# A change to a kernel

A Trainium2 kernel in Tile. Each change is traced through the code before it is run; then its result is given, and at the end why.

## The inputs

From the reference program:

~~~python
kernel_name = 'mk_gnn_preln_d1_gnn_r8_674e66'
~~~

The reference program's inputs, by name, type and shape:

~~~text
x: float32 [6250, 128]
src: int32 [200000]
dst: int32 [200000]
edge_attr_4: float32 [200000, 4]
L0_gnn_t_emb: float32 [512]
L0_gnn_c1_w1: float32 [260, 128]
L0_gnn_c1_b1: float32 [128]
L0_gnn_c1_g: float32 [128]
L0_gnn_c1_bt: float32 [128]
L0_gnn_c1_w2: float32 [128, 128]
L0_gnn_c1_b2: float32 [128]
L0_gnn_c2_w1: float32 [260, 128]
L0_gnn_c2_b1: float32 [128]
L0_gnn_c2_g: float32 [128]
L0_gnn_c2_bt: float32 [128]
L0_gnn_c2_w2: float32 [128, 128]
L0_gnn_c2_b2: float32 [128]
L0_gnn_tm_w: float32 [512, 128]
L0_gnn_tm_b: float32 [128]
L0_gnn_n1_g: float32 [128]
L0_gnn_n1_b: float32 [128]
L0_gnn_n2_g: float32 [128]
L0_gnn_n2_b: float32 [128]
L0_gnn_qw: float32 [128, 128]
L0_gnn_qb: float32 [128]
L0_gnn_kw: float32 [128, 128]
L0_gnn_kb: float32 [128]
L0_gnn_vw: float32 [128, 128]
L0_gnn_vb: float32 [128]
L0_gnn_ew: float32 [4, 8]
L0_gnn_eb: float32 [8]
L0_gnn_ow: float32 [128, 128]
L0_gnn_ob: float32 [128]
L0_gnn_an_g: float32 [128]
L0_gnn_an_b: float32 [128]
~~~

## The kernel

This version passes the check below. Parts that the changes do not touch are left out, as marked.

~~~python
from contextlib import ExitStack
import concourse.bass as bass
import concourse.tile as tile
from concourse import mybir, bass_isa
from concourse.masks import make_identity
from concourse._compat import with_exitstack
FP = mybir.dt.float32
BF = mybir.dt.bfloat16
I32 = mybir.dt.int32
AF = mybir.ActivationFunctionType
ALU = mybir.AluOpType
AX = mybir.AxisListType
DVE = mybir.EngineType.DVE
SP = mybir.EngineType.SP
ORDERED = (DVE, SP, mybir.EngineType.Activation, mybir.EngineType.PE)
STOP = object()
PSUM = bass.MemoryType.PSUM
DRAM = bass.MemoryType.DRAM
P = 128
D = 128
H = 8
HD = 16
NT = 1
CH = NT * P
TPC = 8
EPC = TPC * P
G = 8
GC = 2
BN = 4
LG = 2
WN = 96
RN = 92
SOON = 24
TAILS = [6, 5, 4, 3]
BY_ACT = 26
KE = 5
KW = WN + KE
DB = D + H
PITCH = D + 4
VK = H * (HD + 1)
KV = 2 * D
EPS = 1e-5
BIG = 1e30
PAD_DST = 1 << 20
@with_exitstack
def kernel_body(ctx: ExitStack, tc: tile.TileContext, x, src, dst, eat, w, out):
    nc = tc.nc
    N = x.shape[0]
    EI = src.shape[1]
    NCH = -(-EI // TPC)
    EW = NCH * TPC
    NW = -(-N // P)
    FULL = N // P
    TAIL = N - FULL * P
    const = ctx.enter_context(tc.tile_pool(name="const", bufs=1))
    tab = ctx.enter_context(tc.tile_pool(name="tab", bufs=1))
    dram = ctx.enter_context(tc.tile_pool(name="dram", bufs=1, space=DRAM))
    gpc = ctx.enter_context(ExitStack())
    GB = 4
    gp_conv = gpc.enter_context(tc.tile_pool(name="gpc", bufs=GB))
    hpc = gpc.enter_context(tc.tile_pool(name="hpc", bufs=1))
    h0 = hpc.tile([P, NW, D], FP, name="h0")
    def by_chunk(t):
        return t.rearrange("p (c t) -> p c t", t=TPC)
    def by_quarter(op, n):
        q = -(-n // 4)
        for a in range(0, n, q):
            op(slice(a, min(a + q, n)))
    ident = const.tile([P, P], FP, name="ident")
    make_identity(nc, ident)
    iota_i = hpc.tile([P, P], I32, name="iota_i")
    nc.gpsimd.iota(iota_i, pattern=[[1, P]], base=0, channel_multiplier=0)
    iota_pi = const.tile([P, 1], I32, name="iota_pi")
    nc.gpsimd.iota(iota_pi, pattern=[[1, 1]], base=0, channel_multiplier=1)
    iota_j = const.tile([P, P], FP, name="iota_j")
    iota_p = const.tile([P, 1], FP, name="iota_p")
    eps_t = const.tile([P, 1], FP, name="eps_t")
# ... lines 78 to 80 left out
    minus_p = const.tile([P, 1], FP, name="minus_p")
    nc.vector.tensor_scalar(minus_p, iota_p, -1.0, None, ALU.mult)
    src_i = const.tile([P, EW], I32, name="src_i")
    wab = {i: hpc.tile([P, 2 * D], FP, name=f"wab_{i}") for i in (1, 2)}
    def load_wab(i):
        for j in range(2):
            nc.sync.dma_start(out=wab[i][:, j * D:(j + 1) * D], in_=w[f"c{i}_w1"][j * D:(j + 1) * D, :])
    def centre(pool, t, n):
        mean = pool.tile([P, 2 * H], FP, name="mean")
        np_ = t.shape[0]
        nc.vector.tensor_reduce(mean[:np_, :n], t.rearrange("p (g c) -> p g c", c=HD), AX.X, ALU.add)
        nc.vector.scalar_tensor_tensor(
            t.rearrange("p (g c) -> p g c", c=HD), mean[:np_, :n, None].to_broadcast([np_, n, HD]),
            -1.0 / HD, t.rearrange("p (g c) -> p g c", c=HD), ALU.mult, ALU.add)
    rows = {}
    def load_row(queue, name):
        v = w[name]
        rows[name] = (const if name in ("ob", "an_g", "an_b") else hpc).tile([P, D], FP, name=f"r_{name}")
        queue.dma_start(
            out=rows[name], in_=bass.AP(tensor=v.tensor, offset=v.offset, ap=[[0, P], [1, D]]))
    def attribute_rows(pool, i):
        t = pool.tile([5, D], FP, name="wcb")
        nc.sync.dma_start(out=t[0:4, :], in_=w[f"c{i}_w1"][2 * D:2 * D + 4, :])
        nc.sync.dma_start(out=t[4:5, :], in_=w[f"c{i}_b1"][None, :])
        return t
    flat = tab.tile([P, (NW + 1) * VK], FP, name="flat")
    U = flat[:, :(NW + 1) * PITCH].rearrange("p (w c) -> p w c", c=PITCH)
    T = flat.rearrange("p (w h c) -> p w h c", h=H, c=HD + 1)
    cnt = tab.tile([P, 2, NW], FP, name="cnt")
    M = tab.tile([P, NW + 1, H], FP, name="M")
    kf = tab.tile([P, 1], FP, name="kf")
    h2_d = dram.tile([NW * P, D], FP, name="h2_d")
    a_d = {i: dram.tile([(NW + 1) * P, D], FP, name=f"a_d{i}") for i in (1, 2, 3)}
    b_d = {i: dram.tile([NW * P, D], FP, name=f"b_d{i}") for i in (1, 2)}
    kv_d = dram.tile([NW * P, KV], FP, name="kv_d")
    wc_d = {i: dram.tile([KE, D], FP, name=f"wc_d{i}") for i in (1, 2)}
    web_d = dram.tile([KE, DB], FP, name="web_d")
    dwl_d = dram.tile([P, EW], FP, name="dwl_d")
    dmod_d = dram.tile([P, EW], FP, name="dmod_d")
    rel_d = dram.tile([EW, P], FP, name="rel_d")
    nbs_d = dram.tile([NCH, H, EPC], BF, name="nbs_d")
    nbe_d = dram.tile([NCH, H, EPC], BF, name="nbe_d")
    dm0 = const.tile([P, EW], BF, name="dm0")
    ef = const.tile([P, EW], BF, name="ef")
    mask = const.tile([P, 2, NCH], FP, name="mask")
    nm2 = const.tile([P, 2, NCH], FP, name="nm2")
    lo_i = const.tile([P, NCH], I32, name="lo_i")
    w0_i = const.tile([P, NCH], I32, name="w0_i")
    w0_f = const.tile([P, NCH], FP, name="w0_f")
    trips_i = const.tile([1, NCH], I32, name="trips_i")
    nout_i = const.tile([1, 1], I32, name="nout_i")
    NWD = max(0, (NW - 8) // BN * BN)
    fix_i = {i: const.tile([1, 2], I32, name=f"fix_i{i}") for i in (1, 3)}
    def by_node(table_d, wi, m):
        return table_d[wi * P:(wi + m) * P, :].rearrange("(w p) c -> p w c", p=P)
    def to_rows(t, d_, scale, ps, sb, k, queue):
        m = min(4 * P, EW - k)
        full = m // P
# ... lines 139 to 153 left out
    with tc.tile_pool(name="node0", bufs=1) as np_, tc.tile_pool(name="prep", bufs=1) as pp, \
            tc.tile_pool(name="rot", bufs=3) as rt, tc.tile_pool(name="rows", bufs=2) as rp, \
            tc.tile_pool(name="ps_t", bufs=3, space=PSUM) as pst, \
            tc.tile_pool(name="ps_o", bufs=4, space=PSUM) as pso:
        A = h0
        if TAIL:
            nc.vector.memset(A[:, FULL, :], 0.0)
        d_i = pp.tile([P, EW], I32, name="d_i")
        prev_i = pp.tile([P, EW], I32, name="prev_i")
        step = 8
        def load_x(a, eng):
            b = min(a + step, FULL)
            if b > a:
                eng.dma_start(out=A[:, a:b, :], in_=x[a * P:b * P, :].rearrange("(w p) c -> p w c", p=P))
# ... lines 168 to 191 left out
        zeros = np_.tile([P, D], FP, name="zeros")
# ... lines 193 to 195 left out
        st0 = np_.tile([P, 3, NW], FP, name="st0")
        keep = {}
        for a in range(0, NW, 4):
# ... lines 199 to 204 left out
            sq = rt.tile([P, 4, D], FP, name="sq0")
# ... lines 206 to 211 left out
            tp = pst.tile([P, 4, P], FP, name="tp")
            for i in range(m):
                nc.tensor.transpose(tp[:, i, :], A[:, a + i, :], ident)
            tT = np_.tile([P, 4, P], FP, name=f"tT{a}")
            nc.scalar.copy(tT[:, :m, :], tp[:, :m, :])
            o = pso.tile([P, 4, P], FP, name="o")
            for i in range(m):
                nc.tensor.matmul(o[:, i, :], lhsT=tT[:, i, :], rhs=wab[1][:, D:], start=True, stop=True)
            b = rt.tile([P, 4, D], FP, name="b0")
# ... lines 221 to 223 left out
        d_f = pp.tile([P, EW], FP, name="d_f")
        nc.vector.tensor_copy(d_f, d_i)
        red = pp.tile([P, 2, NCH], FP, name="red")
        redm = pp.tile([P, 2, NCH], FP, name="redm")
        tmp = pp.tile([P, EW], FP, name="tmp")
        not_first = pp.tile([P, 1], FP, name="not_first")
# ... lines 230 to 237 left out
        for a, (m, tT) in keep.items():
            o = pso.tile([P, 4, P], FP, name="o")
            for i in range(m):
                nc.tensor.matmul(o[:, i, :], lhsT=tT[:, i, :], rhs=wab[1][:, :D], start=True, stop=True)
            b = rt.tile([P, 4, D], FP, name="a0")
            nc.scalar.copy(b[:, :m, :], o[:, :m, :])
            last = nc.sync.dma_start(out=by_node(a_d[1], a, m), in_=b[:, :m, :])
        low = pp.tile([P, NCH], FP, name="low")
        nc.vector.tensor_scalar(low, redm[:, 0, :], -1.0, None, ALU.mult)
        good = pp.tile([P, NCH], FP, name="good")
        nc.vector.tensor_scalar(good, redm[:, 1, :], 0.5, None, ALU.is_lt)
        rel = pp.tile([P, EW], FP, name="rel")
        main = pp.tile([P, EW], FP, name="main")
        def over(t, c):
            return t[:, c, None].to_broadcast([P, c.stop - c.start, TPC])
        def relative(c):
            r, m = by_chunk(rel)[:, c, :], by_chunk(main)[:, c, :]
            nc.vector.tensor_tensor(r, by_chunk(d_f)[:, c, :], over(low, c), ALU.subtract)
            nc.vector.scalar_tensor_tensor(m, r, float(RN), over(good, c), ALU.is_lt, ALU.mult)
            nc.vector.scalar_tensor_tensor(r, r, 1.0, m, ALU.add, ALU.mult)
            nc.vector.tensor_scalar(r, r, 1.0, None, ALU.subtract)
        by_quarter(relative, NCH)
        for k in range(0, EW, 4 * P):
            for _ in to_rows(rel, rel_d, 1.0, pst.tile([P, 4, P], FP, name="tp"),
                             rp.tile([P, 4, P], FP, name="sb"), k, nc.scalar):
# ... lines 263 to 266 left out
        lm_i = pp.tile([P, NCH], I32, name="lm_i")
        nc.vector.tensor_scalar(lm_i, lo_i, P - 1, None, ALU.bitwise_and)
        lm = pp.tile([P, NCH], FP, name="lm")
# ... lines 270 to 272 left out
        dm_i = pp.tile([P, EW], I32, name="dm_i")
# ... lines 274 to 278 left out
    NPK = 3
    pk = [const.tile([P, DB], FP, name=f"pk{j}") for j in range(NPK)]
    for t in pk:
        nc.vector.memset(t, 0.0)
    cols = {n: hpc.tile([P, 1], FP, name=f"k_{n}") for n in ("n1_g", "n1_b", "n2_g", "n2_b", "tm_b")}
    squares = {n: (const if n == "ow" else hpc).tile([P, D], FP, name=f"w_{n}") for n in ("c1_w2", "c2_w2", "ow")}
    qkv_t = hpc.tile([P, 3, D], FP, name="qkv_t")
    def spread(i):
        sizes, n = (TAILS[::-1], G) if i == 3 else ([GC] + [1] * 4, GC)
        rest, out = NCH, []
        while rest:
            out.insert(0, min(rest, sizes.pop(0) if sizes else n))
            rest -= out[0]
        return out
    def steps_of(i):
        ends, due, n = {}, {}, 0
        for m in spread(i):
            ends[n + m] = list(range(n, n + m))
            due.setdefault(n + m + (i == 3 or n < NCH - SOON), []).extend(ends[n + m])
            n += m
        waiting, todo, left = [], [], NCH
        while left:
            n = len(todo)
            waiting += due.get(n, ())
            steps = min([m for m in due if m > n], default=n + 1) - n
            k = -(-len(waiting) // steps)
            todo.append(waiting[:k])
            waiting = waiting[k:]
            left -= k
        return ends, todo
    def plan_batches(i):
        ends, todo = steps_of(i)
        out, done = [], 0
        for n, now in enumerate(todo):
            done += len(now)
            if n % 8 == (4 if i == 3 else 1) and n > (40 if i == 3 else 80) and n + 6 < NCH \
                    and (i == 3 or n + 5 in ends):
                out.append((n, max(done - 3, 0)))
        return out if NWD else []
    plans = {1: plan_batches(1), 3: plan_batches(3)}
    plans[2] = plans[1]
    at_i = {i: const.tile([1, max(len(plans[i]), 1)], I32, name=f"at_i{i}") for i in (1, 3)}
    for i in (1, 3):
        plans[i] = plan_batches(i)
    def deferred(dp, ps):
        def tiles(*names):
            return [dp.tile([P, EW], t, name=n) for n, t in names]
        i1, i2, f1, f2 = tiles(("i1", I32), ("i2", I32), ("f1", FP), ("f2", BF))
        def batches():
            later = dp.tile([1, NCH + 1], FP, name="later")
            zero = dp.tile([1, NCH], FP, name="zero")
            nc.vector.memset(zero, 0.0)
            nc.vector.memset(later[:, NCH:], float(NWD))
            nc.vector.tensor_tensor_scan(
                later[:, NCH - 1::-1], zero, w0_f[0:1, ::-1], float(NWD), ALU.add, ALU.min)
            yield
            nc.vector.memset(zero, float(BN))
            for i in (1, 3):
                p = plans[i]
                if not p:
                    nc.vector.memset(last[i], 0.0)
                    continue
                row = dp.tile([1, NCH], FP, name="brow")
                for j, (_, k) in enumerate(p):
                    nc.vector.tensor_copy(row[:, j:j + 1], later[:, k:k + 1])
                yield
                n = len(p)
                row2 = dp.tile([1, NCH], FP, name="brow2")
                nc.vector.tensor_tensor_scan(row2[:, :n], zero[:, :n], row[:, :n], 0.0, ALU.add, ALU.min)
                nc.vector.tensor_copy(last[i], row2[:, n - 1:n])
                nc.vector.tensor_scalar(row[:, :n], row2[:, :n], float(BN), 0.0, ALU.subtract, ALU.max)
                nc.vector.tensor_copy(at_i[i][:, :n], row[:, :n])
                yield
        def to_mend():
            for i in (1, 3):
                t = dp.tile([1, 2], FP, name="mend")
                q = dp.tile([1, 1], I32, name="mend_i")
                nc.vector.tensor_scalar(t[:, 0:1], last[i], -1.0, float(NWD + BN - 1), ALU.mult, ALU.add)
                nc.vector.tensor_copy(q, t[:, 0:1])
                nc.vector.tensor_scalar(q, q, BN.bit_length() - 1, None, ALU.arith_shift_right)
                nc.vector.tensor_copy(t[:, 0:1], q)
                nc.vector.tensor_scalar(t[:, 1:2], most, float(NWD // BN) / NCH, None, ALU.mult)
                nc.vector.tensor_tensor(t[:, 1:2], t[:, 0:1], t[:, 1:2], ALU.max)
                nc.vector.tensor_tensor(t[:, 0:1], t[:, 1:2], most, ALU.max)
                nc.vector.tensor_scalar(t[:, 0:1], t[:, 0:1], 1.0, None, ALU.min)
                nc.vector.tensor_copy(fix_i[i], t)
        last = {i: dp.tile([1, 1], FP, name=f"last{i}") for i in (1, 3)}
        most = dp.tile([1, 1], FP, name="most")
        red = dp.tile([P, NCH], FP, name="redd")
        is_end = dp.tile([P, 2], FP, name="is_end")
        row = dp.tile([1, 4, NCH], FP, name="row")
        hi_i = dp.tile([1, NCH], I32, name="hi_i")
        def bank():
            return ps.tile([P, 4, P], FP, name="nd", tag="nd")
        def as_row(t, to):
            for k in range(0, NCH, P):
                n = min(P, NCH - k)
                tp = bank()
                nc.tensor.transpose(tp[:n, 0, :], t[:, k:k + n], ident)
                yield
                col = dp.tile([P, 1], FP, name="col")
                nc.vector.tensor_reduce(col[:n], tp[:n, 0, :], AX.X, ALU.max)
                yield
                tp = bank()
                nc.tensor.transpose(tp[:1, 0, :n], col[:n], ident[:n, :n])
                yield
                nc.vector.tensor_copy(to[:, k:k + n], tp[:1, 0, :n])
                yield
        def in_rows(t, d_):
            for c in range(0, NCH, P):
                n = min(P, NCH - c)
                for a in range(0, TPC, 4):
                    tp = bank()
# ... lines 392 to 394 left out
                    sb = dp.tile([P, 4 * P], BF, name="sbd")
# ... lines 396 to 401 left out
        def weights():
# ... lines 403 to 413 left out
            web = dp.tile([5, DB], FP, name="web")
# ... lines 415 to 430 left out
        def time():
            TD = w["t_emb"].shape[0]
            KT = TD // P
            te = dp.tile([P, KT], FP, name="te")
            nc.sync.dma_start(out=te, in_=w["t_emb"].rearrange("(k p) -> p k", p=P))
            tmw = dp.tile([P, KT, D], FP, name="tmw")
# ... lines 437 to 444 left out
            teb = dp.tile([P, KE], FP, name="teb")
# ... lines 446 to 531 left out
    WHY = "a window of the table, by the prep above"
    def value(t, c, engine, top):
        return nc.values_load(t[0:1, c:c + 1] if isinstance(c, int) else t[0:1, bass.ds(c, 1)],
                              engines=[engine], min_val=0, max_val=top,
                              skip_runtime_bounds_check_because=WHY)
    class Numbers:
        def __init__(self, t, engine, top):
            self.t, self.engine, self.top, self.of = t, engine, top, {}
        def __getitem__(self, c):
            if c not in self.of:
                m = min(4, NCH - c)
                _, got = nc.values_load_multi_w_load_instructions(
                    self.t[0:1, c:c + m], engines=[self.engine], min_val=0, max_val=self.top,
                    skip_runtime_bounds_check_because=WHY)
                self.of = dict(zip(range(c, c + m), got))
            return self.of[c]
    class Chunk:
        oh = pe = v = None
    def load_group(c, pools):
        n = min(LG, NCH - c)
        m = min(n * TPC, EI - c * TPC)
        t = pools["ohT"].tile([P, LG, EPC], FP, name="ohT")
        f = t.rearrange("p c e -> p (c e)")
        nc.sync.dma_start(
            out=f[:WN, :m * P],
            in_=rel_d[c * TPC:c * TPC + m, :].rearrange("t p -> (t p)")[None, :].to_broadcast([WN, m * P]))
        nc.sync.dma_start(out=f[WN:KW, :m * P], in_=eat[:, c * EPC:c * EPC + m * P])
        pools[c // LG] = t
# ... lines 560 to 563 left out
        at = slice(c * TPC, c * TPC + k.nt)
# ... lines 565 to 575 left out
    def compared(k):
        nc.scalar.activation(k.ohT[:WN, :], k.ohT[:WN, :], AF.Square, bias=minus_p[:WN])
        nc.scalar.activation(k.ohT[:WN, :], k.ohT[:WN, :], AF.Relu, bias=1.0, scale=-4.0)
    class Ring:
        def __init__(self, name, bufs):
            self.name, self.bufs = name, bufs
            sem = lambda n: [tc.alloc_semaphore(f"{name}_{n}"), 0]
            self.first = [sem(f"f{j}") for j in range(bufs)]
            self.rest = [sem(f"r{t}") for t in range(1, TPC - 1)]
        def mark(self, h, c, t, last):
            key = f"{self.name}_{c}"
            if t == last:
# ... lines 588 to 597 left out
    def gather(k, g, table_d, ring=None):
        behind = None
        for t in range(k.nt):
# ... lines 601 to 605 left out
            if behind is not None:
                tc.add_manual_dep(
# ... lines 608 to 612 left out
    def onehot(k, pools, iota):
        k.oh = pools["oh"].tile([P, TPC, P], FP, name="oh")
        return nc.vector.tensor_tensor(
            k.oh[:, :k.nt, :], iota[:, None, :].to_broadcast([P, k.nt, P]),
            k.dm[:, :, None].to_broadcast([P, k.nt, P]), ALU.is_equal)
    def mend(i, body, pools, batch):
        why = "a count of loops, by the prep above"
        some = nc.values_load(fix_i[i][0:1, 0:1], min_val=0, max_val=1, skip_runtime_bounds_check_because=why)
        with tc.For_i(0, some, 1):
            leftovers(body, pools)
            if NWD:
                n = nc.values_load(fix_i[i][0:1, 1:2], min_val=0, max_val=NWD // BN,
                                   skip_runtime_bounds_check_because=why)
                with tc.For_i(0, n, 1) as r:
                    batch(nc.s_assert_within(NWD - BN - r * BN, 0, NWD - BN, skip_runtime_bounds_check_because=WHY))
    def leftovers(body, pools):
# ... lines 629 to 632 left out
        def at(c, m):
            return slice(c * m, (c + 1) * m) if isinstance(c, int) else bass.ds(c * m, m)
        def one(c):
# ... lines 636 to 638 left out
            with tc.For_i(0, n, 1) as r:
                k = Chunk()
                k.nt = TPC
                k.ea = lp.tile([KE, EPC], FP, name="l_ea")
# ... lines 643 to 646 left out
                else:
                    k.src = lp.tile([P, TPC], I32, name="l_src")
                    nc.sync.dma_start(out=k.src, in_=src[:, at(c, TPC)])
                    nc.sync.dma_start(out=k.ea, in_=eat[:, at(c, EPC)])
                dw = lp.tile([P, TPC], FP, name="l_dw")
                nc.sync.dma_start(out=dw, in_=dwl_d[:, at(c, TPC)])
                k.dm = lp.tile([P, TPC], FP, name="l_dm")
# ... lines 654 to 666 left out
    def left_rows(k, pools, rows_d, bank):
        lp = pools["left"]
        k.rows = lp.tile([P, DB], FP, name="l_rows")
# ... lines 670 to 672 left out
        k.ohf = lp.tile([P, TPC, P], FP, name="l_ohf")
# ... lines 674 to 679 left out
    def in_order(start):
        last = {}
        for i in nc.cur_bb.bb.instructions[start:]:
            if i.engine in last:
                tc.add_manual_dep(
                    i, last[i.engine].name,
                    mybir.DependencyInfo(mybir.DependencyClass.NoSync, mybir.DependencyReason.DATA),
                    reason="in_order")
            if i.engine in ORDERED:
                last[i.engine] = i
    def pipeline(i, stage, aside=iter(())):
        start = len(nc.cur_bb.bb.instructions)
        ends, todo = steps_of(i)
        starts = {n: j for j, (n, _) in enumerate(plans[i])}
        ahead = stage.ahead
        ks, under_way, said = {}, [], {}
        def go_on(n, those):
            for g in those:
                if said.get(g) == "held" and n + 1 in ends:
                    continue
                said[g] = next(g, STOP)
                if said[g] is STOP:
                    under_way.remove(g)
# ... lines 703 to 705 left out
        stage.products(ks[0])
        for n, seconds in enumerate(todo):
            if n + ahead < NCH:
                ks[n + ahead] = stage.fetch(n + ahead)
            if n + 1 < NCH and stage.soon:
                stage.products(ks[n + 1])
            run = [ks[c] for c in ends.get(n, ())]
            stage.root(run)
            early = stage.soon and n > NCH - SOON
            if early:
                ahead_of = [g for g in under_way if said.get(g) not in ("var", "root")]
                go_on(n, ahead_of)
            if n + ahead < NCH and stage.soon:
                compared(ks[n + ahead])
            first = (lambda k: lambda: stage.first(k))(ks[n]) if n < NCH else None
            stage.then = [ks[c] for c in (todo[n + 1] if n + 1 < len(todo) else ()) if c in ks]
            if stage.second(run, [ks.pop(c) for c in seconds], first) and first:
                first()
            stage.finish()
            if n + ahead < NCH and not stage.soon:
                compared(ks[n + ahead])
            if n + 1 < NCH and not stage.soon:
                stage.products(ks[n + 1])
            if n < NCH:
                stage.early(ks, n, todo[n + 1])
            if n in starts:
                for _ in aside:
                    pass
                under_way.append(stage.batch(starts[n]))
            go_on(n, [g for g in under_way if not early or g not in ahead_of])
            if n > 4:
                next(aside, None)
# ... lines 738 to 744 left out
    class Nodes:
        def __init__(self, pool, bank):
            self.pool, self.bank = pool, bank
        def tile(self, m, tag, **kw):
            return self.pool.tile([P, BN, D], FP, name=f"n_{tag}", tag=tag, **kw)[:, :m, :]
        def in_bank(self, t, m):
            tp = self.bank()
            for j in range(m):
                nc.tensor.transpose(tp[:, j, :], t[:, j, :], ident)
            return tp[:, :m, :]
        def turned(self, t, m, tag="x", silu=None):
            tp = self.in_bank(t, m)
            out = self.tile(m, tag)
            if silu:
                nc.scalar.activation(out, tp, AF.Silu, bias=cols[f"{silu}_b"], scale=cols[f"{silu}_g"])
            else:
                nc.scalar.copy(out, tp)
            return out
        def times(self, tT, m, rhs):
            o = self.bank()
            for j in range(m):
                nc.tensor.matmul(o[:, j, :], lhsT=tT[:, j, :], rhs=rhs, start=True, stop=True)
            return o[:, :m, :]
        def squares_of(self, A, m):
            sq = self.tile(m, "x")
            nc.scalar.activation(sq, A, AF.Square)
            return sq.rearrange("p w (g c) -> p (w g) c", c=HD)
        def inverse(self, A, m):
            n = m * H
            v = A.rearrange("p w (g c) -> p (w g) c", c=HD)
            nc.vector.tensor_tensor(v, v, self.rs[:, :n, None].to_broadcast([P, n, HD]), ALU.mult)
        def with_row(self, A, m, r, op):
            nc.vector.tensor_tensor(A, A, rows[r][:, None, :].to_broadcast([P, m, D]), op)
        def scaled(self, A, m, g, b):
            self.inverse(A, m)
            self.with_row(A, m, g, ALU.mult)
            self.with_row(A, m, b, ALU.add)
    def rows_of(table_d, w, m):
        at = bass.ds(w * P, m * P) if not isinstance(w, int) else slice(w * P, (w + m) * P)
        return table_d[at, :].rearrange("(w p) c -> p w c", p=P)
    def span(w, m):
        return bass.ds(w, m) if not isinstance(w, int) else slice(w, w + m)
    def conv_nodes(b, i, w, m, idle=0, last=False):
        at = span(w, m)
        c = b.pool.tile([P, 2, BN], FP, name="n_c")
        if i == 1:
            nc.vector.tensor_scalar(c[:, 0, :m], U[:, at, D], 1.0, None, ALU.max)
            nc.vector.tensor_scalar(c[:, 1, :m], U[:, at, D], 1.0, None, ALU.min)
            nc.vector.reciprocal(c[:, 0, :m], c[:, 0, :m])
            nc.vector.tensor_copy(cnt[:, :, at], c[:, :, :m])
        else:
            nc.vector.tensor_copy(c[:, :, :m], cnt[:, :, at])
        st = b.tile(m, "x")
        nc.vector.tensor_tensor(st, U[:, at, :D], c[:, 0, :m, None].to_broadcast([P, m, D]), ALU.mult)
        yield
        tT = b.turned(st, m)
        yield
        o = b.times(tT, m, squares[f"c{i}_w2"])
        yield
        A = b.tile(m, "A")
# ... lines 805 to 811 left out
        if i == 1 or last:
            b.inverse(A, m)
            h0T = b.in_bank(h0[:, at, :], m) if i == 2 else None
            yield
            for _ in range(idle + 2 * (idle > 0)):
                yield
            tT = b.turned(A, m, "t", silu=f"n{i}")
            if i == 2:
                nc.vector.tensor_tensor(tT, tT, h0T, ALU.add)
        else:
            b.scaled(A, m, f"n{i}_g", f"n{i}_b")
            yield
            nc.scalar.activation(A, A, AF.Silu)
            yield
            nc.vector.tensor_tensor(A, A, h0[:, at, :], ALU.add)
            yield
            for _ in range(idle):
                yield
            nc.sync.dma_start(out=rows_of(h2_d, w, m), in_=A)
            tT = b.turned(A, m, "t")
        yield
        if i == 1:
# ... lines 834 to 838 left out
        for rhs, bias, d_ in ends:
            o = b.times(tT, m, rhs)
            if bias:
                yield
            if done:
                nc.sync.dma_start(out=rows_of(done[0], w, m), in_=done[1])
            t = b.tile(m, "o")
            if bias:
                nc.vector.tensor_tensor(t, o, rows[bias][:, None, :].to_broadcast([P, m, D]), ALU.add)
            else:
                nc.scalar.copy(t, o)
                yield
            done = d_, t
        if bias:
            yield
        nc.sync.dma_start(out=rows_of(done[0], w, m), in_=done[1])
        if i == 2 and last:
            nc.sync.dma_start(out=rows_of(h2_d, w, m), in_=b.turned(tT, m))
    def residuals(pool, w, m, whole, other=None):
        hx = [p.tile([P, m, D], FP, name=f"n_{n}") for p, n in ((pool, "h2"), (other or pool, "xr"))]
        nc.sync.dma_start(out=hx[0], in_=rows_of(h2_d, w, m))
        if whole > 0:
            nc.sync.dma_start(out=hx[1][:, :whole, :], in_=rows_of(x, w, whole))
        if whole < m:
            nc.sync.dma_start(out=hx[1][:TAIL, whole, :], in_=x[FULL * P:N, :])
        return hx
    def add_x(engine, A, xr, whole, m):
        if whole > 0:
            engine.tensor_tensor(A[:, :whole, :], A[:, :whole, :], xr[:, :whole, :], ALU.add)
        if whole < m:
            engine.tensor_tensor(A[:TAIL, whole, :], A[:TAIL, whole, :], xr[:TAIL, whole, :], ALU.add)
    def attention_nodes(b, w, m, hx=None):
        at = span(w, m)
        rec = b.pool.tile([P, BN, H], FP, name="n_rec")[:, :m, :]
        nc.vector.tensor_scalar(rec, T[:, at, :, HD], 1e-6, None, ALU.max)
        nc.vector.reciprocal(rec, rec)
        st = b.tile(m, "x")
        nc.vector.tensor_tensor(
            st.rearrange("p w (h c) -> p w h c", c=HD), T[:, at, :, :HD],
            rec[:, :, :, None].to_broadcast([P, m, H, HD]), ALU.mult)
        whole = m if not isinstance(w, int) else min(m, FULL - w)
        rest = hx
        if rest is None:
            hx = residuals(b.pool, w, m, whole)
        yield
        tT = b.turned(st, m)
        yield "held"
        o = b.times(tT, m, squares["ow"])
        yield
        A = b.tile(m, "A")
# ... lines 889 to 909 left out
    def nodes_of(b, i, w, m, hx=None):
        return attention_nodes(b, w, m, hx) if i == 3 else conv_nodes(b, i, w, m, last=hx is not None)
    def own_root(b, var, n):
        sd = b.pool.tile([P, BN * H], FP, name="n_sd")
        nc.scalar.activation(sd[:, :n], var[:, :n], AF.Sqrt, bias=eps_t, scale=1.0 / HD)
        yield
        b.rs = b.pool.tile([P, BN * H], FP, name="n_rs")
        nc.vector.reciprocal(b.rs[:, :n], sd[:, :n])
    def with_root(b, batch):
        var = b.pool.tile([P, BN * H], FP, name="n_var")
        b.var = lambda: var
        for r in batch:
            yield r
            if r == "root":
                yield from own_root(b, var, BN * H)
    def batch_at_once(b, i, w):
        for _ in with_root(b, nodes_of(b, i, w, BN)):
            pass
    def last_nodes(i, hx=True):
        with tc.tile_pool(name="lastn", bufs=1) as lp, tc.tile_pool(name="lastp", bufs=6, space=PSUM) as ps:
            n = NW - NWD
            var, sd, rs = (lp.tile([P, n * H], FP, name=f"ln_{t}") for t in ("var", "sd", "rs"))
            nc.scalar.activation(sd[:, :1], eps_t, AF.Sqrt)
            going = []
            for a in range(0, n, 3):
                m = min(3, n - a)
                b = Nodes(lp_of(lp, a), lambda: ps.tile([P, BN, D], FP, name="ln_ps"))
# ... lines 937 to 946 left out
    class lp_of:
        def __init__(self, pool, a):
            self.pool, self.a = pool, a
        def tile(self, shape, dtype, name, tag=None):
            rot = {} if tag not in ("x", "o") else {"bufs": 2}
            return self.pool.tile(shape, dtype, name=f"{name}_{self.a}", tag=f"{tag or name}_{self.a}", **rot)
    def conv(i):
# ... lines 954 to 959 left out
        with ExitStack() as es:
            pool = lambda n, b, **kw: es.enter_context(tc.tile_pool(name=f"{n}{i}", bufs=b, **kw))
# ... lines 962 to 965 left out
            hs = [hp.tile([P, TPC, PITCH], FP, name=f"h{j}") for j in range(GC + 2)]
# ... lines 967 to 969 left out
            cps = ps_.tile([P, 4 * D], FP, name="cps")
# ... lines 971 to 975 left out
            nodes = Nodes(np_of(np_, "A", "o"), lambda: nd.tile([P, BN, D], FP, name="nd", tag="nd"))
            side = es.enter_context(ExitStack())
            aside = iter(())
            if i == 1:
                aside = deferred(side.enter_context(tc.tile_pool(name="dp", bufs=1)), nd)
            def over_edges(r, n):
                return r[:, None, :].to_broadcast([P, n, D])
            def hidden(k, terms):
                k.m = ps_.tile([P, TPC, D], FP, name="m", tag="m", bufs=2)
                for t in range(k.nt):
                    for j, (lhs, rhs) in enumerate(terms):
                        nc.tensor.matmul(k.m[:, t, :], lhsT=lhs[:, t * P:(t + 1) * P], rhs=rhs,
                                         start=(j == 0), stop=(j == len(terms) - 1))
            def first(k, var, j):
                n = k.nt
                k.mt = k.h[:, :n, :D]
                nc.vector.tensor_tensor(k.mt, k.m[:, :n], k.g[:, :n], ALU.add)
                sq = wk.tile([P, TPC, D], FP, name="sq")
                nc.scalar.activation(sq[:, :n], k.mt, AF.Square)
                at = j * TPC * H
                return lambda: nc.vector.tensor_reduce(
                    var[:, at:at + n * H], sq[:, :n].rearrange("p t (g c) -> p (t g) c", c=HD), AX.X, ALU.add)
            NV = GC * TPC * H
            def deviations(n, var, also=0):
                sd = vp.tile([P, NV + BN * H], FP, name="sd")
                nc.scalar.activation(sd[:, :n + also], var[:, :n + also], AF.Sqrt, bias=eps_t, scale=1.0 / HD)
                return sd
            def normed(k):
                nc.vector.tensor_tensor(
                    k.mt.rearrange("p t (g c) -> p t g c", c=HD), k.mt.rearrange("p t (g c) -> p t g c", c=HD),
                    k.rs.rearrange("p (t g) -> p t g", g=H)[:, :, :, None].to_broadcast([P, k.nt, H, HD]), ALU.mult)
                nc.vector.tensor_tensor(k.mt, k.mt, over_edges(gam, k.nt), ALU.mult)
                nc.vector.tensor_tensor(k.mt, k.mt, over_edges(bet, k.nt), ALU.add)
                nc.scalar.activation(k.mt, k.mt, AF.Silu)
            def summed(k):
                k.u = ps_.tile([P, 3, PITCH], FP, name="u", tag="u", bufs=2)
                for t in range(k.nt):
                    nc.tensor.matmul(k.u[:, 0, :wide], lhsT=k.oh[:, t, :], rhs=k.h[:, t, :wide],
                                     start=(t == 0), stop=(t == k.nt - 1))
            def by_window(k):
                for q in range(2):
                    nc.scalar.activation(k.u[:, 1 + q, :wide], k.u[:, 0, :wide], AF.Copy,
                                         scale=mask[:, q, k.c:k.c + 1])
            def add_late(k):
                s = U[:, bass.ds(wins[k.c], 2), :wide]
                nc.vector.tensor_tensor(s, s, k.u[:, 1:, :wide], ALU.add)
            class Stage:
                ahead, soon = 2, True
                sums, late, roots, next = [], [], False, 0
                var, j, sd = None, 0, None
                def fetch(self, c):
                    k = loads(c, pools, a_d[i], self.ahead)
                    k.g = gp.tile([P, TPC, D], FP, name="g")
                    gather(k, k.g, b_d[i], ring)
                    k.h = hs[c % len(hs)]
                    return k
                def finish(self):
                    pass
                def products(self, k):
                    hidden(k, [(k.ohT[:KW], k.pk[:KW, :D])])
                def first(self, k):
                    if self.j == 0:
                        self.var = vp.tile([P, NV + BN * H], FP, name="var")
                    k.reduce = first(k, self.var, self.j)
                    self.j += 1
                def reduce(self, k):
                    k.reduce()
                def early(self, ks, n, then):
                    for k in [ks[c] for c in sorted(ks) if c <= n and ks[c].oh is None][:1]:
                        if n == NCH - 1 or k.c <= self.next:
                            onehot(k, pools, iota)
                def root(self, run):
                    if run:
                        n = sum(k.nt for k in run) * H
                        self.sd = deviations(n, self.var, NV + BN * H - n if self.roots else 0)
                        self.j = 0
                def second(self, run, ks, first):
                    if run and ks and run[0].c <= ks[-1].c:
                        self.inverse(run)
                        run = []
                    for k in ks:
                        self.next = k.c + 1
                        if k.oh is None:
                            onehot(k, pools, iota)
                        if k.c >= NCH - SOON and self.sums:
                            by_window(self.sums[0])
                            self.late.append(self.sums.pop())
# ... lines 1063 to 1072 left out
                def inverse(self, run):
                    if run:
                        n = sum(k.nt for k in run) * H
                        nc.vector.reciprocal(rs_ps[:, :n], self.sd[:, :n])
                        for j, k in enumerate(run):
                            k.rs = rs_ps[:, j * TPC * H:(j * TPC + k.nt) * H]
                        if self.roots:
                            nodes.rs = np_.tile([P, BN * H], FP, name="n_rs")
                            nc.vector.reciprocal(nodes.rs, self.sd[:, NV:])
                        self.roots = False
                def batch(self, j):
                    w = nc.values_load(at_i[1][0:1, j:j + 1], engines=[DVE, SP], min_val=0,
                                       max_val=max(NWD - BN, 0), skip_runtime_bounds_check_because=WHY)
                    for r in conv_nodes(nodes, i, w, BN, idle=4 if j + 1 < len(plans[i]) else 0):
                        self.roots |= r == "root"
                        yield r
                def flush(self):
                    for k in self.late:
                        add_late(k)
                    by_window(self.sums[0])
                    add_late(self.sums[0])
            stage = Stage()
            nodes.var = lambda: stage.var[:, NV:]
            pipeline(i, stage, aside)
            side.close()
            pools["left"] = pool("left", 1)
            wcl = pools["left"].tile([KE, D], FP, name="wcl")
            nc.sync.dma_start(out=wcl, in_=wc_d[i])
            def left(k):
                left_rows(k, pools, a_d[i], nodes.bank)
                k.g = gp.tile([P, TPC, D], FP, name="g")
                gather(k, k.g, b_d[i])
                k.h = hs[0]
                hidden(k, [(k.ohf.rearrange("p t e -> p (t e)"), k.rows[:, :D]), (k.ea, wcl)])
                var = vp.tile([P, NV + BN * H], FP, name="var")
# ... lines 1108 to 1113 left out
                nc.vector.tensor_tensor(s, s, k.u[:, 0, :wide], ALU.add)
            mend(1, left, pools, lambda w: batch_at_once(nodes, i, w))
        last_nodes(i)
    class np_of:
        def __init__(self, pool, *two):
            self.pool, self.two = pool, two
        def tile(self, shape, dtype, name, tag=None):
            rot = {} if tag not in self.two else {"bufs": 2}
            return self.pool.tile(shape, dtype, name=name, tag=tag or name, **rot)
# ... lines 1123 to 1129 left out
    fin = ctx.enter_context(tc.tile_pool(name="fin", bufs=1))
    with ExitStack() as es:
        pool = lambda n, b, **kw: es.enter_context(tc.tile_pool(name=f"{n}a", bufs=b, **kw))
# ... lines 1133 to 1137 left out
        us = [ps_.tile([P, 512], FP, name=f"us{j}") for j in range(2)]
        AL, UP, IO = VK + H + 1, VK + 3 * H + 1, 3 * VK + 3 * H + 1
        iota_b = wk.tile([P, D], BF, name="iota_b")
# ... lines 1141 to 1143 left out
        def iota_of(k):
            return us[k.c % 2][:, IO:IO + D // 2].bitcast(BF)
        def banks():
            return ps_.tile([P, 2, 512], FP, name="blk", tag="blk")
        def bank():
            return banks()[:, 0, :].rearrange("p (t e) -> p t e", e=P)
        nodes = Nodes(np_of(pool("np", 1)), bank)
        TB = 3
        WHOLE = TPC // TB
        def products(k, terms):
            k.qe = ps_.tile([P, WHOLE + 1, 512], FP, name="qe", tag="qe")
            for t in range(k.nt):
                at = t % TB * DB
                for j, (lhs, rhs) in enumerate(terms):
                    nc.tensor.matmul(k.qe[:, t // TB, at:at + DB], lhsT=lhs[:, t * P:(t + 1) * P], rhs=rhs,
                                     start=(j == 0), stop=(j == len(terms) - 1))
        def banks_of(nt):
            full, rest = divmod(nt, TB)
            return [(slice(0, full), TB)] * (full > 0) + [(slice(full, full + 1), rest)] * (rest > 0)
        def logits(k, lg):
            ebs = wk.tile([P, TPC, H], FP, name="ebs")
# ... lines 1165 to 1173 left out
            l3 = wk.tile([P, TPC, H], FP, name="l3")
# ... lines 1175 to 1177 left out
        def load_runs(run, bp):
            nb = {}
            for name, d_ in (("nbs", nbs_d), ("nbe", nbe_d)):
                nb[name] = bp.tile([G * H, EPC], BF, name=name)
                nc.sync.dma_start(
                    out=nb[name][:len(run) * H, :],
                    in_=d_[run[0]:run[-1] + 1, :, :].rearrange("c h e -> (c h) e"))
            return nb
        def maxima(run, lg, nb, bp):
# ... lines 1187 to 1189 left out
            fw = bp.tile([G * H, EPC], FP, name="fw")
# ... lines 1191 to 1203 left out
            wl = vp.tile([P, TPC, G, H], FP, name="wl")
            e3 = ef[:, c0 * TPC:(c0 + n) * TPC].rearrange("p (c t) -> p t c", t=TPC)
            nc.vector.tensor_tensor(lg[:, :nt, :n, :], lg[:, :nt, :n, :], rm[:, :nt, :n, :], ALU.subtract)
            pe = ps_.tile([P, TPC, G, H], FP, name="pe", tag="pe")
# ... lines 1208 to 1212 left out
        def weighted(k):
            k.v = vp.tile([P, TPC, VK + H + 1], FP, name="v", bufs=2)
            v4 = k.v[:, :, :VK].rearrange("p t (h c) -> p t h c", c=HD + 1)
            nc.scalar.copy(v4[:, :k.nt, :, HD], k.pe)
            nc.vector.tensor_tensor(
                v4[:, :k.nt, :, :HD], k.g[:, :k.nt, D:].rearrange("p t (h c) -> p t h c", c=HD),
                k.pe[:, :, :, None].to_broadcast([P, k.nt, H, HD]), ALU.mult)
        def sums(k, wide):
            k.u = us[k.c % 2]
            for t in range(k.nt):
                nc.tensor.matmul(k.u[:, :wide], lhsT=k.oh[:, t, :], rhs=k.v[:, t, :wide],
                                 start=(t == 0), stop=(t == k.nt - 1))
        def merge(k, m, tt, cm, n):
            mn = wk.tile([P, n, H], FP, name="mn")
            nc.vector.tensor_tensor(mn, cm, m, ALU.max)
            d = wk.tile([P, 2, n, H], FP, name="d")
            nc.vector.tensor_tensor(d[:, 0], m, mn, ALU.subtract)
            nc.vector.tensor_tensor(d[:, 1], cm, mn, ALU.subtract)
            nc.vector.tensor_copy(m, mn)
            k.al = k.u[:, AL:AL + n * H].rearrange("p (q h) -> p q h", h=H)
            nc.scalar.activation(k.al, d[:, 0], AF.Exp)
            k.be = wk.tile([P, n, H], FP, name="be")
            nc.scalar.activation(k.be, d[:, 1], AF.Exp)
        def add(k, tt, n):
            tt = tt.rearrange("p q (h c) -> p q h c", c=HD + 1)
            nc.vector.tensor_tensor(tt, tt, k.al[:, :, :, None].to_broadcast([P, n, H, HD + 1]), ALU.mult)
            up = k.u[:, UP:UP + n * VK].rearrange("p (q h c) -> p q h c", h=H, c=HD + 1)
            u = k.u[:, :VK].rearrange("p (h c) -> p h c", c=HD + 1)
            for q in range(n):
                nc.vector.tensor_tensor(
                    up[:, q], u, k.be[:, q, :, None].to_broadcast([P, H, HD + 1]), ALU.mult)
            nc.vector.tensor_tensor(tt, tt, up, ALU.add)
        t3 = flat.rearrange("p (w c) -> p w c", c=VK)
        def merge_late(k):
            pres = k.u[:, VK + H:VK + H + 1]
            nm = wk.tile([P, 2], FP, name="nm")
            nc.vector.scalar_tensor_tensor(
                nm, pres.to_broadcast([P, 2]), BIG, nm2[:, :, k.c], ALU.mult, ALU.add)
            cm = wk.tile([P, 2, H], FP, name="cm")
            nc.vector.tensor_tensor(
                cm, k.u[:, None, VK:VK + H].to_broadcast([P, 2, H]), nm[:, :, None].to_broadcast([P, 2, H]), ALU.add)
            merge(k, M[:, bass.ds(k.win, 2), :], None, cm, 2)
        def add_late(k):
            add(k, t3[:, bass.ds(k.win, 2), :], 2)
        def onehot_by_act(k):
            k.oh = pools["oh"].tile([P, TPC, P], FP, name="oh")
            for t in range(k.nt):
                nc.scalar.activation(k.oh[:, t, :], iota_j, AF.Square, bias=k.dm[:, t:t + 1], scale=-1.0)
            nc.scalar.activation(k.oh[:, :k.nt, :], k.oh[:, :k.nt, :], AF.Relu, bias=1.0, scale=-1.0)
        class Stage:
# ... lines 1263 to 1265 left out
            def __init__(self, bp):
                self.bp = bp
                self.runs = list(steps_of(3)[0].values())
                self.nb = load_runs(self.runs.pop(0), bp)
            def fetch(self, c):
                k = loads(c, pools, a_d[3], self.ahead)
                k.g = gp.tile([P, TPC, KV], FP, name="g")
                gather(k, k.g, kv_d, ring)
                return k
            def products(self, k):
                products(k, [(k.ohT[:KW], k.pk[:KW])])
            def first(self, k):
                if self.j == 0:
                    self.lg = wk.tile([P, TPC, G, H], FP, name="lg")
                if k.nt < TPC:
                    nc.vector.memset(self.lg[:, k.nt:, self.j, :], 0.0)
                logits(k, self.lg[:, :, self.j, :])
                self.j += 1
            def reduce(self, k):
                pass
            def early(self, ks, n, then):
                for c in then[:2]:
                    if c >= NCH - BY_ACT:
                        onehot_by_act(ks[c])
            def root(self, run):
                if self.nb is None and self.runs:
                    self.nb = load_runs(self.runs.pop(0), self.bp)
# ... lines 1293 to 1318 left out
            def values(self, k):
                weighted(k)
                nc.scalar.copy(k.v[:, :k.nt, VK:VK + H], k.wl)
                nc.scalar.copy(k.v[:, :k.nt, VK + H], ef[:, k.c * TPC:k.c * TPC + k.nt])
            def values_ahead(self, ks):
                for k in ks[:1]:
                    if k.pe is not None and k.v is None:
                        self.values(k)
            def finish(self):
                for _ in self.pieces:
                    pass
                self.values_ahead(self.then)
            def batch(self, j):
                w = nc.values_load(at_i[3][0:1, j:j + 1], engines=[DVE, SP], min_val=0,
                                   max_val=max(NWD - BN, 0), skip_runtime_bounds_check_because=WHY)
                return with_root(nodes, attention_nodes(nodes, w, BN))
            def flush(self):
                self.sums[0].win = wins[self.sums[0].c]
                for k in self.late:
                    add_late(k)
                merge_late(self.sums[0])
                add_late(self.sums[0])
        with tc.tile_pool(name="bpa", bufs=1) as bp, tc.tile_pool(name="ohTa", bufs=2) as pools["ohT"]:
# ... lines 1342 to 1348 left out
        webl = pools["left"].tile([KE, DB], FP, name="webl")
        nc.sync.dma_start(out=webl, in_=web_d)
        def left(k):
# ... lines 1352 to 1354 left out
            k.g = gp.tile([P, TPC, KV], FP, name="g")
            gather(k, k.g, kv_d)
            products(k, [(k.ohf.rearrange("p t e -> p (t e)"), k.rows), (k.ea, webl)])
            lg = lp.tile([P, TPC, H], FP, name="l_lg")
            logits(k, lg)
            neg = lp.tile([P, 4, P], FP, name="l_neg")
            part = lp.tile([P, H, 2], FP, name="l_part")
            junk = lp.tile([P, 4, P], FP, name="l_junk")
# ... lines 1363 to 1370 left out
            cm = lp.tile([P, H], FP, name="l_cm")
            nc.vector.tensor_reduce(cm, part, AX.X, ALU.max)
            me = ps_.tile([P, TPC, H], FP, name="l_me", tag="pe")
# ... lines 1374 to 1377 left out
            k.pe = lp.tile([P, TPC, H], FP, name="l_pe")
# ... lines 1379 to 1386 left out
_WEIGHTS = ['t_emb', 'c1_w1', 'c1_b1', 'c1_g', 'c1_bt', 'c1_w2', 'c1_b2', 'c2_w1', 'c2_b1', 'c2_g',
            'c2_bt', 'c2_w2', 'c2_b2', 'tm_w', 'tm_b', 'n1_g', 'n1_b', 'n2_g', 'n2_b', 'qw', 'qb',
            'kw', 'kb', 'vw', 'vb', 'ew', 'eb', 'ow', 'ob', 'an_g', 'an_b']
def kernel(**inputs):
# ... lines 1391 to 1396 left out
    def columns(a, fill):
        flat = np.full((chunks * CH,), fill, a.dtype)
        flat[:n_edges] = a
        return np.ascontiguousarray(flat.reshape(chunks, NT, P).transpose(2, 0, 1).reshape(P, chunks * NT))
# ... lines 1401 to 1405 left out
    def given(name, a):
        arrays[f"in_{name}_dram"] = a
        return nc.dram_tensor(f"in_{name}_dram", a.shape, mybir.dt.from_np(a.dtype), kind="ExternalInput").ap()
    args = [given("x", x), given("src", columns(src, 0)), given("dst", columns(dst, PAD_DST)), given("eat", eat)]
    w = {n: given(n, np.ascontiguousarray(inputs[f"L0_gnn_{n}"])) for n in _WEIGHTS}
    out = nc.dram_tensor("out_0_dram", x.shape, FP, kind="ExternalOutput").ap()
# ... lines 1412 to 1416 left out
~~~

## The check

Each version is built for the chip and then run in the instruction-level simulator with its race detector on. The run must end, and the outputs must be finite and agree with the reference within bounds. A version can fail by a data race, a semaphore race, a deadlock, NaN or inf, wrong values, a read of memory that it has not written, or a refusal by the build. The simulator fills memory that was never written with NaN and refuses most reads of bytes that still belong to an earlier tile. Tile gives a tile its slot at its first write; tiles of one tag take their slots in the order in which the code first writes them, while other ready work may be reordered; a deadlock over slots is found when the kernel is built. The race detector takes semaphore waits and drains, with what follows from them, as order. Queue order serves between TensorE's matmuls and transposes, except in the row-tile case below; on another engine it does not order a compute instruction's write after an earlier compute instruction's read, whatever the distance. It also counts as data races, when nothing orders them, two engines on one PSUM bank and 32-partition quadrant, reads included; two matmuls from different row tiles of one tiling mode into one bank and quadrant; and two Pool instructions in which different Q7 cores both read or both write the same 16 partitions, the cores being counted from each operand's start partition. A wait on an engine's compute instruction covers its earlier compute instructions. Most reads of SBUF or PSUM bytes last written under another tensor's name are refused, padding included.

## Change 1, to the kernel above

~~~diff
--- before.py
+++ after.py
@@ -314,6 +314,10 @@
             if n % 8 == (4 if i == 3 else 1) and n > (40 if i == 3 else 80) and n + 6 < NCH \
                     and (i == 3 or n + 5 in ends):
                 out.append((n, max(done - 3, 0)))
+        if i == 3 or len(out) < 2:
+            return out if NWD else []
+        n = out[-1][0] - 2
+        out[-1] = n, max(sum(len(now) for now in todo[:n + 1]) - 3, 0)
         return out if NWD else []
     plans = {1: plan_batches(1), 3: plan_batches(3)}
     plans[2] = plans[1]
@@ -752,13 +756,14 @@
             for j in range(m):
                 nc.tensor.transpose(tp[:, j, :], t[:, j, :], ident)
             return tp[:, :m, :]
-        def turned(self, t, m, tag="x", silu=None):
+        def turned(self, t, m, tag="x"):
             tp = self.in_bank(t, m)
             out = self.tile(m, tag)
-            if silu:
-                nc.scalar.activation(out, tp, AF.Silu, bias=cols[f"{silu}_b"], scale=cols[f"{silu}_g"])
-            else:
-                nc.scalar.copy(out, tp)
+            nc.scalar.copy(out, tp)
+            return out
+        def silu_of(self, tp, m, n):
+            out = self.tile(m, "t")
+            nc.scalar.activation(out, tp, AF.Silu, bias=cols[f"{n}_b"], scale=cols[f"{n}_g"])
             return out
         def times(self, tT, m, rhs):
             o = self.bank()
@@ -784,7 +789,7 @@
         return table_d[at, :].rearrange("(w p) c -> p w c", p=P)
     def span(w, m):
         return bass.ds(w, m) if not isinstance(w, int) else slice(w, w + m)
-    def conv_nodes(b, i, w, m, idle=0, last=False):
+    def conv_nodes(b, i, w, m, idle=0, last=False, fine=False):
         at = span(w, m)
         c = b.pool.tile([P, 2, BN], FP, name="n_c")
         if i == 1:
@@ -815,7 +820,10 @@
             yield
             for _ in range(idle + 2 * (idle > 0)):
                 yield
-            tT = b.turned(A, m, "t", silu=f"n{i}")
+            tp = b.in_bank(A, m)
+            if fine:
+                yield
+            tT = b.silu_of(tp, m, f"n{i}")
             if i == 2:
                 nc.vector.tensor_tensor(tT, tT, h0T, ALU.add)
         else:
@@ -838,7 +846,7 @@
         done = None
         for rhs, bias, d_ in ends:
             o = b.times(tT, m, rhs)
-            if bias:
+            if bias or fine:
                 yield
             if done:
                 nc.sync.dma_start(out=rows_of(done[0], w, m), in_=done[1])
@@ -1083,7 +1091,8 @@
                 def batch(self, j):
                     w = nc.values_load(at_i[1][0:1, j:j + 1], engines=[DVE, SP], min_val=0,
                                        max_val=max(NWD - BN, 0), skip_runtime_bounds_check_because=WHY)
-                    for r in conv_nodes(nodes, i, w, BN, idle=4 if j + 1 < len(plans[i]) else 0):
+                    for r in conv_nodes(nodes, i, w, BN, idle=(0, 2 * i - 2, 4)[min(len(plans[i]) - 1 - j, 2)],
+                                        fine=i == 1 and j + 1 == len(plans[i])):
                         self.roots |= r == "root"
                         yield r
                 def flush(self):
~~~

### Trace

1. The hunks in order.
- `plan_batches`: for i=1 with at least two entries, the last start moves from n to n-2 and its `done` index is recomputed. It touches `at_i[1]`, `last[1]` and `plans[2]`.
- `turned` loses `silu`. `silu_of` writes tag "t" from a given bank.
- `conv_nodes` gains `fine`, with a yield between `b.in_bank(A, m)` and `silu_of`.
- Loop over `ends`: `if bias or fine: yield` after `times`, so a bank tile stays open over a step.
- `batch`: idle becomes `(0, 2 * i - 2, 4)[min(len(plans[i]) - 1 - j, 2)]`. Conv 1 gets 0, 0, 4 and conv 2 gets 0, 2, 4 (last, second-last, earlier). `fine` holds only for the last batch of conv 1.

2. Plan values. `ends` for i=1 has keys two apart, then four of one. A kept entry needs `n + 5 in ends`. Moving by 2 keeps the parity, so n'+5 is still an end, and `self.roots` still meets `root(run)` there. `sum(len(now) for now in todo[:n + 1]) - 3` is the loop's `done - 3` at that n, so the window bound fits the new time. The list length is unchanged, so `at_i` keeps its shape. This closes on the sum.

3. Helper split. `silu_of` reads `cols["n1_b"]` and `cols["n1_g"]` through `f"{n}_b"`, the same names as before. Its operands are a PSUM input and an SBUF output on ScalarE, which is legal. No remaining printed caller passes `silu=`. It closes.

4. How many "nd" banks can conv have? PSUM has 8 banks of 2 KiB per partition.
- `m` is [P, 8, 128] fp32 = 4096 B = 2 banks, with bufs=2: 4 banks.
- `u` is 3*132*4 = 1584 B = 1 bank, with bufs=2: 2 banks.
- `cps` is 2048 B: 1 bank.

That makes 7, so `nd.tile(..., tag="nd")` has at most one slot, whatever the omitted pool line says. Every `in_bank` and `times` of a batch therefore needs the previous "nd" tile to be fully read first. `deferred` shares the slot, but `for _ in aside: pass` empties it before a batch starts.

5. Step table of one batch that starts at a.
- a: `st`. a+1: `turned` (bank opened and closed in one piece). a+2: `times`, held. a+3: A is made from `o`.
- Lines 805-811 are partly hidden. `n + 5 in ends`, with the "root" handshake, puts "root" at a+4, and `inverse` or `scaled` at a+5.
- Conv 2 then has Silu at a+6, the h0 add at a+7, and h2 store plus `turned(A, m, "t")` at T = a+8+idle.

The `ends` list is hidden for conv 2. Its products are q, k and v from `qkv_t` [P, 3, D], with bias: T+1 `times` 1, held; T+2 add 1, `times` 2, held; T+3 add 2, `times` 3, held; T+4 add 3. Check against the old plan: the earlier batch has T = a+12 and closes at a+16. The last batch (start a+8, idle 0) has its T at a+16, behind it in `under_way`. The two just fit, which supports the count.

6. Conv 1 with the new timing; let s be the second-last start and s+6 the last. The third-last (start s-8, idle 4, six idle yields) turns at s+4. With bias-free ends it opens and closes a bank inside each later piece. The second-last holds s+2 to s+3 and turns at s+6. Its products at s+7 and s+8 are also closed in their pieces, if there are two of them. The last holds s+8 to s+9, behind the second-last's piece at s+8. `fine` holds the bank from s+12 to s+13 and during the products, when no other batch is left. Tag "t" at s+6: the older generator reads first, then the newer writes. No fault appears here.

7. Conv 2, second-last against last. The second-last has idle 2: T = s+10, holding s+11 to s+14. The last starts at s+6: `turned` s+7, `times` s+8 to s+9, T = s+14. At s+14 the older one closes first. That pair fits.

8. Conv 2, third-last against last: does the move by two leave room? The third-last starts at s-8 with idle 4, so T = s+4. It does `times` 1 at s+5, `times` 2 at s+6 and `times` 3 at s+7, and its add 3 comes at s+8. The last starts at s+6, so its `tT = b.turned(st, m)` runs at s+7. In that step the older generator has just opened product 3 and yielded. `in_bank` then wants the only "nd" slot, whose reader is a step later in the code. Formerly the last start was s+8 and its `turned` s+9, after the hold ended at s+8.

9. Can the machine get past this? `in_order` chains the instructions on PE, ACT and DVE. The transposes of s+7 wait for DVE's add 3 of s+8. `nc.scalar.copy(out, tp)` on ACT waits for the transposes. In the early regime `go_on(n, ahead_of)` comes before `stage.first`. So ACT's later `Square` of the edge chunk in step s+7 stands behind that copy, and DVE's `tensor_reduce` of it stands before add 3 of s+8. The chain is add 3 -> DVE reduce -> ACT Square -> ACT copy -> PE transposes -> slot release by add 3. It is closed. Reordering cannot help, because the added edges fix each engine's order. If hidden lines shifted `root` by two steps, T would be s+6 and the bank would be held from s+7, colliding at the same step.

10. Does a third-last batch exist? It needs `len(plans[2]) >= 3`: starts 81, 89, 97 and so on with n+6 < NCH, so an even NCH of at least 104. NCH is not printed. The starts must yield about NWD/BN batches, otherwise `mend` does the work in slow loops, and the original idle of 4 is sized for batches that follow each other. As an illustration, NCH=128 and NW=32 give NWD=24, six batches and starts 81 to 121 before the last is moved, exactly enough. More than two is likely. With only two, step 7 shows the pair fitting.

11. Remaining places. Moving the start by two stays inside the last 24 steps, so the early regime does not change. The drain after the loop lies in the omitted lines 738-744 and is not judged. SBUF gains no tile.

12. Weighing. Plan values, operands, tags and conv 1 hold. The fault is in conv 2: the last batch's transpose at s+7 needs the single "nd" bank that the third-last batch's third product holds until s+8, and fixed engine order closes a cycle. It depends on the hidden `ends` list having three entries and on there being at least three batches. The first is supported by how the old schedule fits, the second by step 10. The forecast is a slot deadlock found at the build.

Verdict before the run: it deadlocks (chance of passing: 22 in 100).

### Result

The version deadlocked.

~~~text
DeadlockException: Deadlock detected!
Tile nd_28741 (needed by I-28742, InstMatmult from kernel.py::757) is waiting for a slot of tag 'nd' (without tag= or offset=, a tile's tag is its name) of pool 'nd2' (bufs=1); all of that tag's slots are held by nd_28735.
Tile g_28937 (needed by I-28940, InstDMACopy from kernel.py::605) is waiting for a slot of tag 'g' (without tag= or offset=, a tile's tag is its name) of pool 'gpc' (bufs=4); all of that tag's slots are held by g_28621, g_28696, g_28787, g_28863.
If the tiles on a line above must be live at the same time, raise bufs= for their tag or give some of them another tag.
  line 1421, in kernel: with tile.TileContext(nc) as tc:
~~~

## Trying a fix

Step 8 found it: `nd_28741` is the transpose of line 757 in the last batch's `turned`, and `nd_28735`, the single `nd2` slot's holder, the third-last's product 3. The `g` line follows. The older batch must close one step earlier; delaying the start would undo the change.

~~~diff
--- before.py
+++ after.py
@@ -838,5 +838,6 @@
             nc.sync.dma_start(out=rows_of(h2_d, w, m), in_=A)
             tT = b.turned(A, m, "t")
-        yield
+        if i == 1 or idle < 4:
+            yield
         if i == 1:
             ends = ((wab[2][:, D:], None, b_d[2]), (wab[2][:, :D], None, a_d[2]))
~~~

The third-last batch now turns and opens product 1 at s+4 and adds product 3 at s+7, ahead of the last batch's transpose. The second-last's bank closed at s+3; its later hold, s+11 to s+14, still fits. Tags `A`, `o` and `t` are free in time, and no tile is added. The risks are a bank use in the left-out lines at s+4, which is unlikely, and a fault in the left-out drain. Chance of passing: 85 in 100.

The patched version passed the check.

The run confirms that no slot cycle remains, and the patch cures it; the patched version was not run on a chip. Every conv 2 batch with idle 4 gives up the step between its second turn and product 1; the last start stays at s+6. "delaying the start would undo the change": in conv 2 alone it would undo only that part. Product 3 as the holder and the bank closed at s+3 were read from left-out lines, unflagged.

## Why change 1 failed

The rule comes from the check's text and the code: a tile waits for its tag's slot, so with one slot no node tile's last read may stand behind the next node tile's first write, whether through data or through the order on each engine that `in_order` fixes.

Before the change, a last start at s+8 put its first `turned` at s+9, after the third-last batch's add at s+8. `plans[2] = plans[1]` carried the shift into conv 2.

On a chip. The build stops while the instructions are being ordered, so no program exists and nothing reaches a chip.

The trace in hindsight. The forecast was right, by the right cause. Step 8 decided it, on the single bank of step 4, and the message confirms `bufs=1` and conv 2. A recount gives the same numbers: 4096 B, 1584 B and 2048 B in step 4; T = s+4, product 3 held s+7 to s+8, `turned` at s+7.

Step 2 describes `ends` wrongly: `spread` puts a last group of two behind the four of one. Its parity argument still holds, because two entries need an even NCH and n'+5 is then at most NCH-4. Step 5 guessed three biased products and the place of "root" from left-out lines. Step 9's place for the reduce rests on its call in left-out lines, and the call of `in_order` is in left-out lines too; both are unflagged there. Step 10 took at least three batches as likely. The results settle the bank count and that conv 2's node tiles collide. The patched version's pass fits the step table. It also shows that there are at least three batches, since the patch alters only conv 2 batches with idle 4, and with fewer than three there are none. The number of products stays unprinted.

To carry over. When a batch start or idle count moves in a software pipeline whose generators share a one-slot PSUM tag, tabulate for every conv that uses the plan the steps at which each live batch opens and reads the slot, the batch two starts back included.
